# A change to a kernel

A Trainium2 kernel in raw Bass. Each change is traced through the code before it is run; then its result is given, and at the end why.

## The kernel

This version passes the check below. Parts that the changes do not touch are left out, as marked.

~~~python
from contextlib import ExitStack
import concourse.bass as bass
from concourse import mybir
F32 = mybir.dt.float32
F32R = mybir.dt.float32r
I32 = mybir.dt.int32
I16 = mybir.dt.int16
ALU = mybir.AluOpType
ACT = mybir.ActivationFunctionType
AX = mybir.AxisListType.X
ds = bass.ds
P = 128
EPS = 1e-5
HEADS = 8
def build(nc, x, src, dst, W_l, b_l, W_r, gamma0, beta0, Wq, Wk, Wv, gamma1, beta1, out):
    N, D = x.shape
# ... lines 17 to 19 left out
    WINDOWS = -(-N // P)
    LAST = N - (WINDOWS - 1) * P
    WIDTH = D + HEADS
    G = 2
    GE = G * P
    GROUPS = -(-E // GE)
    U = 8
    H = U // 2
    ITERS = -(-(GROUPS + WINDOWS - 1) // U)
    STEPS = ITERS * U
    TCH = -(-(STEPS + U) // P)
    TS = TCH * P
# ... lines 32 to 36 left out
    QB = 4
# ... lines 38 to 46 left out
    def sb(ctx, name, shape, dt=F32):
        return ctx.enter_context(nc.sbuf_tensor(name, shape, dt))
    def pb(ctx, name, shape):
        return ctx.enter_context(nc.psum_tensor(name, shape, F32))
    life = ExitStack()
    def sem(name):
        return life.enter_context(nc.semaphore(name))
    def sems(name, n):
        return [sem(f"{name}{k}") for k in range(n)]
    with life:
        sums = sb(life, "sums", [P, WINDOWS * WIDTH])
        src_t = sb(life, "src_t", [P, TS * G], I32)
        rel_t = sb(life, "rel_t", [P, TS * G])
# ... lines 60 to 66 stand in the diff
        alone_count = sem("alone_count")
        def alone(eng):
            eng.sem_inc(alone_count, 1)
        def window(w, width=D):
            return sums[:, ds(w * WIDTH, width)]
        def nc_block():
            def run(program):
                with nc.Block() as block:
                    program(block)
            return run
        def prepare():
            with ExitStack() as ctx:
# ... lines 79 to 83 left out
                before = sb(ctx, "before", [P, GROUPS])
                cnt = sb(ctx, "cnt", [P, 1])
                pos = sb(ctx, "pos", [P, 1])
                step = sb(ctx, "step", [P, TS])
# ... lines 88 to 95 left out
                rel = sb(ctx, "rel", [P, TCH, GE])
# ... lines 97 to 103 left out
                filled, padded, got_first = sem("filled"), sem("padded"), sem("got_first")
                made, const = sem("made"), sem("const")
                first_f, first_b, counted = sem("first_f"), sem("first_b"), sem("counted")
                summed_b, table_row, cols_ps, cols_sb = sem("summed_b"), sem("table_row"), sem("cols_ps"), sem("cols_sb")
                rows_got, masked, turned, stored = sem("rows_got"), sem("masked"), sem("turned"), sem("stored")
                chain = sem("chain")
                @nc_block()
                def _(block):
# ... lines 112 to 125 left out
                    def _(pool):
                        nc.gpsimd.memset(fill[:, 0, :], 0).then_inc(filled, 1)
                        nc.gpsimd.memset(fill[:, 1, :], WINDOWS * P).then_inc(filled, 1)
                        nc.gpsimd.memset(ident[:, :], 0.0).then_inc(made, 1)
                        nc.gpsimd.memset(ones[:, :], 1.0).then_inc(const, 1)
                        exact = dict(allow_small_or_imprecise_dtypes=True)
                        nc.gpsimd.iota(bound[:, :], pattern=[[0, 1]], base=P, channel_multiplier=P, **exact).then_inc(const, 1)
                        nc.gpsimd.iota(part[:, :], pattern=[[0, 1]], base=0, channel_multiplier=1, **exact).then_inc(const, 1)
                        nc.gpsimd.iota(step[:, :], pattern=[[1, TS]], base=0, channel_multiplier=0, **exact).then_inc(const, 1)
                        nc.gpsimd.iota(lane[:, :], pattern=[[1, P]], base=0, channel_multiplier=0, **exact).then_inc(const, 1)
# ... lines 136 to 142 stand in the diff
                            for k, pad in enumerate((src_pad, dst_pad)):
# ... lines 144 to 150 stand in the diff
                        pe.wait_ge(first_f, 1)
                        nc.tensor.matmul(ps_f[:, 0:GROUPS], ones[0:1, :], first[0:1, :], start=True, stop=True).then_inc(first_b, 1)
                        pe.wait_ge(counted, 1)
                        nc.tensor.matmul(ps_b[:, 0:TS], ones[0:WINDOWS - 1, :], passed[0:WINDOWS - 1, :],
                                         start=True, stop=True).then_inc(summed_b, 1)
                        pe.wait_ge(table_row, 1)
                        for k, row in enumerate((grp_c, win)):
                            for c in range(TCH):
                                last = nc.tensor.matmul(ps_c[:, 2 * (k * TCH + c):2 * (k * TCH + c) + 1],
                                                        row[0:1, c * P:(c + 1) * P], ones[0:1, 0:1], start=True, stop=True)
                        last.then_inc(cols_ps, 1)
                        for n, (table, c) in enumerate((t, c) for t in range(2) for c in range(TCH)):
# ... lines 163 to 167 left out
                            for g in range(G):
                                last = nc.tensor.transpose(ps_t[n % 2][:, g * P:(g + 1) * P],
                                                           given[:, g * P:(g + 1) * P], ident[:, :])
                            last.then_inc(turned, 1)
                    @block.vector
                    def _(dve):
                        done = [0]
                        def then(ins):
                            done[0] += 1
                            ins.then_inc(chain, 1)
                            dve.wait_ge(chain, done[0])
# ... lines 179 to 182 left out
                        then(nc.vector.tensor_scalar(before[:, :], ps_f[:, 0:GROUPS], bound[:, 0:1], None, ALU.is_lt))
                        then(nc.vector.tensor_reduce(cnt[:, :], before[:, :], AX, ALU.add))
                        then(nc.vector.tensor_tensor(pos[:, :], cnt[:, :], part[:, :], ALU.add))
                        nc.vector.tensor_scalar(passed[:, :], step[:, :], pos[:, 0:1], None, ALU.is_ge).then_inc(counted, 1)
                        dve.wait_ge(summed_b, 1)
                        then(nc.vector.tensor_tensor(grp[:, :], step[0:1, :], ps_b[0:1, 0:TS], ALU.subtract))
                        then(nc.vector.tensor_scalar(neg[:, :], grp[:, :], 0.0, None, ALU.is_lt))
                        then(nc.vector.tensor_tensor(win[:, :], ps_b[0:1, 0:TS], neg[:, :], ALU.subtract))
                        then(nc.vector.tensor_scalar(col_t[:, :], win[:, :], float(WIDTH), None, ALU.mult))
# ... lines 192 to 197 stand in the diff
                        then(nc.vector.tensor_tensor(new_t[:, 1:TS], win[:, 1:TS], win[:, 0:TS - 1], ALU.not_equal))
                        dve.wait_ge(cols_ps, 1)
                        then(nc.vector.tensor_copy(grp_col[:, :], ps_c[:, 0:2 * TCH:2]))
                        then(nc.vector.tensor_scalar(win_col[:, :], ps_c[:, 2 * TCH:4 * TCH:2], float(P), None, ALU.mult))
                        dve.sem_inc(cols_sb, 1)
                        dve.wait_ge(rows_got, 16 * 2 * TCH)
                        for c in range(TCH):
                            then(nc.vector.tensor_scalar(rel[:, c, :], eidx[:, 1, c, :], win_col[:, c:c + 1], None, ALU.subtract))
                            then(nc.vector.tensor_scalar(inw[:, c, :], rel[:, c, :], 0.0, None, ALU.is_ge))
# ... lines 207 to 210 left out
                            nc.vector.tensor_tensor(idf[:, c, :], eidx[:, 0, c, :], inw[:, c, :], ALU.add).then_inc(masked, 1)
                        for n, (table, c) in enumerate((t, c) for t in range(2) for c in range(TCH)):
                            dve.wait_ge(turned, n + 1)
                            to = (rel_t, src_t)[table][:, c * P * G:(c + 1) * P * G]
                            nc.vector.tensor_copy(to.rearrange("p (s g) -> p g s", g=G),
                                                  ps_t[n % 2][:, 0:GE].rearrange("p (g s) -> p g s", g=G)).then_inc(stored, 1)
        def dense(layer, given, A_bc=None, C_bc=None):
            M = len(given)
            tag = str(layer)
            with ExitStack() as ctx:
# ... lines 221 to 241 left out
                w_in, w_turned, w_high, w_split, b_in = (sem(n + tag) for n in ("w_in", "w_turned", "w_high", "w_split", "b_in"))
                x_in, t_made, t_sum, normal = sems("x_in" + tag, 2), sem("t_made" + tag), sem("t_sum" + tag), sem("normal" + tag)
                var_ready, dev_ready, shift_ready, h_made = (sem(n + tag) for n in ("var_ready", "dev_ready", "shift_ready", "h_made"))
                q_high = sem("q_high" + tag)
                turned, high, split, made, by_act, by_dve = (
                    sem(n + tag) for n in ("turned", "high", "split", "made", "by_act", "by_dve"))
                kept, stored = sems("kept" + tag, 2), sems("stored" + tag, 2)
# ... lines 249 to 251 left out
                def _(block):
                    @block.sync
                    def _(sp):
                        def load(w, par, n=P):
                            if later(w):
                                sp.wait_ge(t_made if layer else h_made, w - 1)
                            sp.dma_start(x_sb[0:n, par, :], x[ds(w * P, n), :]).then_inc(x_in[par], 16)
# ... lines 259 to 262 left out
                        def store(w, par):
                            sp.wait_ge(by_act, w + 1)
                            sp.wait_ge(by_dve, w + 1)
                            rows = ds(w * P, P)
# ... lines 267 to 312 left out
                    def _(dve):
# ... lines 314 to 325 left out
                        def statistics(w, i, par):
                            at = w * 6
                            def then(ins, k):
                                ins.then_inc(normal, 1)
                                dve.wait_ge(normal, at + k)
# ... lines 331 to 437 left out
                    def _(pe):
                        if not layer:
                            for k in range(M):
                                pe.wait_ge(w_in, 16 * (k + 1))
                                for c in range(KC):
# ... lines 443 to 445 left out
                                    for o in range(KC):
                                        last = nc.tensor.transpose(ps_o[n % 2][0][:, o * P:(o + 1) * P],
                                                                   w_st[:, o, c * P:(c + 1) * P], ident[:, :])
                                    last.then_inc(w_turned, 1)
                            pe.wait_ge(b_in, 16)
                            nc.tensor.matmul(ps_o[0][1][:, :], ones[0:1, :], b_row[0:1, :], start=True, stop=True).then_inc(w_turned, 1)
                        def turn(w, par):
# ... lines 453 to 455 left out
                            for c in range(KC):
                                last = nc.tensor.transpose(ps_t[par][:, c * P:(c + 1) * P], h[:, par, c * P:(c + 1) * P], ident[:, :])
                            last.then_inc(turned, 1)
                        def products(w, par):
# ... lines 460 to 463 left out
                            for k in range(M):
                                for c in range(KC):
                                    hi, lo = (t[:, par, c * P:(c + 1) * P] for t in (hT_hi, hT_lo))
                                    for j, (a, b) in enumerate(((hi, w_hi), (hi, w_lo), (lo, w_hi))):
                                        last = nc.tensor.matmul(ps_o[par][k][:, :], a, b[:, k, c, :],
                                                                start=(c == 0 and j == 0), stop=(c == KC - 1 and j == 2))
                                last.then_inc(made, 1)
# ... lines 471 to 474 left out
                            products(w, w)
                        with pe.Fori(1, PAIRS) as i:
                            for par in range(2):
                                turn(2 * i + par + 1, 1 - par)
                                products(2 * i + par, par)
                        products(WINDOWS - 1, 0)
        def aggregate():
            with ExitStack() as ctx:
# ... lines 483 to 491 stand in the diff
                    def _(act):
                        def stage(i, half):
                            nc.scalar.copy(idx[:, half, :], src_t[:, ds((i * U + half * H) * G, H * G)]).then_inc(staged, 1)
                        for half in range(2):
                            stage(0, half)
                        with act.Fori(0, ITERS) as i:
                            for half in range(2):
                                for u in range(half * H, half * H + H):
                                    act.wait_ge(rows_in[u], (i + 1) * 16 * G)
# ... lines 501 to 503 left out
                    def _(pool):
                        limit = pool.alloc_register("limit0")
                        pool.reg_mov(limit, N - 1)
                        pool.wait_ge(cleared, 1)
                        with pool.Fori(0, ITERS) as i:
                            for u in range(U):
                                if u % H == 0:
                                    pool.wait_ge(staged, i * 2 + u // H + 1)
                                pool.wait_ge(ps_made, i * U + u + 1)
                                alone(pool)
                                for g in range(G):
                                    k = (u % H) * G + g
                                    pool.indirect_dma_start(rows[:, u, g, :], None, y_d[0:N, :],
                                                            bass.IndirectOffsetOnAxis(idx[:, u // H, k:k + 1], 0),
                                                            bounds_check=limit, oob_is_err=False).then_inc(rows_in[u], 16)
# ... lines 519 to 571 stand in the diff
                rd = sb(ctx, "rd", [P, WINDOWS])
                sq = sb(ctx, "sq", [P, NB, D])
                z_in, degrees, added_z, rect, squared, zero1, zero2, summed1, summed2 = (
                    sems("z_in", NB), sem("degrees"), sem("added_z"), sem("rect"), sem("squared"), sem("zero1"), sem("zero2"),
                    sem("summed1"), sem("summed2"))
                @nc_block()
                def _(block):
                    @block.sync
                    def _(sp):
                        def load(w, par):
                            sp.wait_ge(added_z, w + 1)
                            sp.dma_start(z[:, par, :], z_d[ds(w * P, P), :]).then_inc(z_in[par], 16)
# ... lines 584 to 588 left out
                    def _(dve):
# ... lines 590 to 599 left out
                        dve.sem_inc(added_z, NB)
                        def add_z(w, i, par):
                            dve.wait_ge(z_in[par], 16 * (i + 1))
                            alone(dve)
                            nc.vector.scalar_tensor_tensor(window(w), window(w), sums[:, ds(w * WIDTH + D + 1, 1)], z[:, par, :],
                                                           ALU.mult, ALU.add).then_inc(added_z, 1)
                        def add_h(w, n=P):
                            dve.wait_ge(rect, w + 1)
                            nc.vector.tensor_tensor(S1[0:n, :], S1[0:n, :], window(w)[0:n, :], ALU.add).then_inc(summed1, 1)
# ... lines 609 to 621 left out
                    def _(act):
                        def rectify(w):
                            act.wait_ge(added_z, w + NB + 1)
                            alone(act)
                            nc.scalar.activation(window(w), window(w), ACT.Relu).then_inc(rect, 1)
                        def square(w, i, par):
# ... lines 628 to 631 left out
                            nc.scalar.activation(sq[:, par, :], window(w), ACT.Square).then_inc(squared, 1)
# ... lines 633 to 642 left out
                    def _(pool):
                        nc.gpsimd.memset(S2[:, :], 0.0).then_inc(zero2, 1)
                        pool.wait_ge(zero2, 1)
                        def add_square(w, par, n=P):
                            pool.wait_ge(squared, w + 1)
                            nc.gpsimd.tensor_tensor(S2[0:n, :], S2[0:n, :], sq[0:n, par, :], ALU.add).then_inc(summed2, 1)
# ... lines 649 to 663 left out
        def coefficients(tag, gamma, beta, S1, S2, A_bc, C_bc):
            with ExitStack() as ctx:
# ... lines 666 to 669 left out
                gb_in, tot, chain, var_ready, dev_ready = (sem(n + tag) for n in ("gb_in", "tot", "cchain", "bn_var", "bn_dev"))
                @nc_block()
                def _(block):
# ... lines 673 to 677 left out
                    def _(pe):
                        nc.tensor.matmul(ps_s[0][:, :], ones[:, :], S1[:, :], start=True, stop=True).then_inc(tot, 1)
                        nc.tensor.matmul(ps_s[1][:, :], ones[:, :], S2[:, :], start=True, stop=True).then_inc(tot, 1)
                        pe.wait_ge(gb_in, 32)
                        for k in range(2):
                            nc.tensor.matmul(ps_s[2 + k][:, :], ones[0:1, :], gb[0:1, k, :], start=True, stop=True).then_inc(tot, 1)
                    @block.vector
                    def _(dve):
                        done = [0]
                        def then(ins):
                            done[0] += 1
                            ins.then_inc(chain, 1)
                            dve.wait_ge(chain, done[0])
# ... lines 691 to 695 left out
                        nc.vector.tensor_scalar(var[:, :], var[:, :], 0.0, EPS, ALU.max, ALU.add).then_inc(var_ready, 1)
                        dve.wait_ge(dev_ready, 1)
                        then(nc.vector.reciprocal(var[:, :], var[:, :]))
                        dve.wait_ge(tot, 4)
                        then(nc.vector.tensor_tensor(A_bc[:, :], ps_s[2][:, :], var[:, :], ALU.mult))
                        then(nc.vector.tensor_tensor(mu[:, :], mu[:, :], A_bc[:, :], ALU.mult))
                        then(nc.vector.tensor_tensor(C_bc[:, :], ps_s[3][:, :], mu[:, :], ALU.subtract))
                    @block.scalar
                    def _(act):
# ... lines 705 to 711 stand in the diff
                hot = sb(ctx, "hot1", [P, U, G, P])
                hotT = sb(ctx, "hotT", [P, 2, G * P], F32R)
                score = sb(ctx, "score", [P, U, G * HEADS])
                wgt = sb(ctx, "wgt", [P, U, G * HEADS])
                idx = sb(ctx, "idx1", [P, 2, H * G], I32)
# ... lines 717 to 729 stand in the diff
                        return None
                    return s, i + (u + delta) // U, (u + delta) % U
                @nc_block()
                def _(block):
                    def times(eng, at, first, last, held):
                        for t in range(first, 0):
                            at(-1, t + U, held(t, t + 1))
                        regs = held(0, U)
                        for u in range(U):
                            at(0, u, regs)
                        with eng.Fori(1, ITERS - 1) as i:
                            regs = held(i * U, None)
                            for u in range(U):
                                at(i, u, regs)
                        regs = held(STEPS - U, STEPS)
                        for u in range(U):
                            at(ITERS - 1, u, regs)
                        for t in range(STEPS, STEPS + last):
                            at(ITERS, t - STEPS, held(t, t + 1))
                    def no_registers(t0, t1):
                        return None
                    def registers(engine, table, lead, most):
                        def held(t0, t1):
                            if t1 is None:
                                vals = load_values(engine, table, t0 + lead, U, most)
                                return lambda u: vals[u]
                            a, b = max(t0 + lead, 0), min(t1 + lead, STEPS)
                            if a >= b:
                                return None
                            vals = load_values(engine, table, a, b - a, most)
                            return lambda u: vals[u - (a - lead) % U]
                        return held
                    @block.sync
                    def _(sp):
                        def fetch(i, u, regs):
                            s, r = i * U + u, u % QB
                            row, col, new = regs
                            sp.wait_ge(expanded, s + 1)
                            sp.dma_start(q[:, ds(col[u], 2 * D)].bitcast(F32), q_d[ds(row[u], P), :], cond=new[u]).then_inc(q_in[r], 16)
# ... lines 769 to 773 left out
                    @block.gpsimd
                    def _(pool):
                        limit = pool.alloc_register("limit1")
                        pool.reg_mov(limit, N - 1)
                        pool.wait_ge(cleared, 1)
                        with pool.Fori(0, ITERS) as i:
                            for u in range(U):
                                if u % H == 0:
# ... lines 782 to 792 stand in the diff
                                                            bass.IndirectOffsetOnAxis(idx[:, u // H, k:k + 1], 0),
                                                            bounds_check=limit, oob_is_err=False).then_inc(rows_in[u], 16)
                    @block.scalar
                    def _(act):
                        act.sem_inc(copied, 1)
                        def stage(i, half):
                            at = ds((i * U + half * H) * G, H * G)
                            nc.scalar.copy(rel[:, half, :], rel_t[:, at])
                            nc.scalar.copy(idx[:, half, :], src_t[:, at]).then_inc(staged, 1)
                        def copy_hot(s, i, u):
                            act.wait_ge(turned, s + 1)
                            act.wait_ge(expanded, s + 3)
                            nc.scalar.copy(hotT[:, u % 2, :], ps_h[:, 0:G * P]).then_inc(copied, 1)
                        def weigh(s, i, u):
                            act.wait_ge(clipped, s + 1)
                            nc.scalar.activation(wgt[:, u, :], score[:, u, :], ACT.Exp).then_inc(weighed, 1)
                            act.wait_ge(weighed, s + 1)
                            for g in range(G):
                                for h in range(HA):
                                    v = kv[:, u, g, D + h * DH:D + (h + 1) * DH]
                                    last = nc.scalar.mul(v, v, wgt[:, u, g * HEADS + h:g * HEADS + h + 1])
                            last.then_inc(by_act, 1)
                        def restage(i, half):
# ... lines 816 to 821 stand in the diff
                            if step := steps(i, u, -1):
                                weigh(*step)
                            if u == H and (not isinstance(i, int) or 0 <= i < ITERS):
                                restage(i, 0)
                            if u == 0 and (not isinstance(i, int) or 0 < i < ITERS):
                                restage(i - 1, 1)
                            if step := steps(i, u, 2):
                                copy_hot(*step)
                        for half in range(2):
                            stage(0, half)
                        times(act, at, -2, 1, no_registers)
# ... lines 833 to 842 stand in the diff
                            k = kv[:, u, :, 0:D]
                            nc.vector.tensor_tensor(k, k, ps_q[:, :].rearrange("p (g d) -> p g d", g=G), ALU.mult).then_inc(multiplied, 1)
                        def scale(s, i, u):
                            dve.wait_ge(weighed, s + 1)
                            v = kv[:, u, :, D + HA * DH:2 * D].rearrange("p g (h d) -> p g h d", d=DH)
                            w = wgt[:, u, :].rearrange("p (g h) -> p g h", g=G)[:, :, HA:HEADS]
                            nc.vector.tensor_tensor(v, v, w.unsqueeze(3).to_broadcast([P, G, HEADS - HA, DH]), ALU.mult).then_inc(by_dve, 1)
                        def reduce(s, i, u):
                            dve.wait_ge(multiplied, s + 2)
                            nc.vector.tensor_reduce(score[:, u, :].rearrange("p (g h) -> p g h", g=G),
                                                    kv[:, u, :, 0:D].rearrange("p g (h d) -> p g h d", h=HEADS),
                                                    AX, ALU.add).then_inc(reduced, 1)
# ... lines 855 to 883 stand in the diff
                            last.then_inc(turned, 1)
                        def expand(s, i, u, col):
                            pe.wait_ge(copied, s + 2)
                            pe.wait_ge(q_in[u % QB], 16 * (i * (U // QB) + u // QB + 1))
                            pe.wait_ge(multiplied, s + 1)
                            for g in range(G):
                                for k in range(2):
# ... lines 891 to 917 stand in the diff
                sq = sb(ctx, "sq1", [P, NB, D])
                ps_1 = pb(ctx, "ps_1", [P, 512])
                zero2, h_in, inverse, weighted, made, squared, summed1, summed2 = (
                    sem("zeroed_S2"), sems("h_in2", NB), sem("inverse"), sem("weighted"), sem("h_made2"), sem("squared1"),
                    sem("summed1b"), sem("summed2b"))
                @nc_block()
                def _(block):
                    @block.sync
                    def _(sp):
                        def load(w, b):
                            sp.wait_ge(made, w + 1)
                            sp.dma_start(h1[:, b, :], h1_d[ds(w * P, P), :]).then_inc(h_in[b], 16)
# ... lines 930 to 934 left out
                    def _(pool):
                        nc.gpsimd.memset(S2[:, :], 0.0).then_inc(zero2, 1)
                        pool.wait_ge(zero2, 1)
                        def add_square(w, b, n=P):
                            pool.wait_ge(squared, w + 1)
                            nc.gpsimd.tensor_tensor(S2[0:n, :], S2[0:n, :], sq[0:n, b, :], ALU.add).then_inc(summed2, 1)
# ... lines 941 to 946 left out
                    def _(pe):
                        def total(w, n=P):
                            pe.wait_ge(made, w + NB + 1)
                            nc.tensor.matmul(ps_1[:, :], ones[0:n, :], window(w)[0:n, :], start=isinstance(w, int) and w == 0,
                                             stop=isinstance(w, int) and w == WINDOWS - 1).then_inc(summed1, 1)
# ... lines 952 to 958 left out
                    def _(act):
                        def square(w, b):
                            act.wait_ge(made, w + NB + 1)
# ... lines 962 to 964 left out
                            nc.scalar.activation(sq[:, b, :], window(w), ACT.Square).then_inc(squared, 1)
# ... lines 966 to 972 left out
                    def _(dve):
                        dve.sem_inc(made, NB)
                        weights = sums[:, :].rearrange("p (w c) -> p w c", c=WIDTH)[:, :, D:WIDTH]
                        nc.vector.tensor_scalar(weights, weights, 1e-6, None, ALU.add).then_inc(inverse, 1)
# ... lines 977 to 995 left out
        def finish(A_bc, C_bc):
            with ExitStack() as ctx:
# ... lines 998 to 1001 left out
                def _(block):
# ... lines 1003 to 1032 left out
                    def _(dve):
# ... lines 1034 to 1036 left out
                        def add(w, i, b):
                            dve.wait_ge(shifted, w + 1)
                            dve.wait_ge(scaled, w + 1)
                            if not isinstance(i, int) or i:
                                dve.wait_ge(stored[b], 16 * i)
                            nc.vector.tensor_tensor(o[:, b, :], window(w), x1[:, b, :], ALU.add).then_inc(done, 1)
# ... lines 1043 to 1074 left out
~~~

## The check

Each version is built for the chip and then run in the instruction-level simulator with its race detector on. The run must end, and the outputs must be finite and agree with the reference within bounds. A version can fail by a data race, a semaphore race, a deadlock, NaN or inf, wrong values, a read of memory that it has not written, or a refusal by the build. The simulator fills memory that was never written with NaN and refuses most reads of bytes that still belong to an earlier tile.

## Change 1, to the kernel above

~~~diff
--- before.py
+++ after.py
@@ -60,7 +60,9 @@
         col_t = sb(life, "col_t", [1, TS], I16)
         row_t = sb(life, "row_t", [1, TS], I16)
         qcol_t = sb(life, "qcol_t", [1, TS], I16)
+        par_t = sb(life, "par_t", [1, TS], I16)
         new_t = sb(life, "new_t", [1, TS], I16)
+        zero = sb(life, "zero", [1, D], F32R)
         ident = sb(life, "ident", [P, P])
         ones = sb(life, "ones", [P, P])
         lane = sb(life, "lane", [P, P])
@@ -136,7 +138,6 @@
                         pool.wait_ge(made, 1)
                         nc.gpsimd.affine_select(out=ident[:, :], in_=ident[:, :], compare_op=ALU.not_equal, fill=1.0,
                                                 base=0, pattern=[[-1, P]], channel_multiplier=1).then_inc(const, 1)
-                        nc.gpsimd.memset(sums[:, :], 0.0).then_inc(made, 1)
                         pool.wait_ge(padded, 64)
                         pool.wait_ge(cols_sb, 1)
                         for c in range(TCH):
@@ -144,7 +145,6 @@
                                 pool.indirect_dma_start(
                                     eidx[:, k, c, :], None, pad[:, :],
                                     bass.IndirectOffsetOnAxis(grp_col[:, c:c + 1], 0)).then_inc(rows_got, 16)
-                        pool.wait_ge(made, 2)
                     @block.tensor
                     def _(pe):
                         pe.wait_ge(const, 6)
@@ -192,6 +192,9 @@
                         nc.vector.tensor_scalar(grp_c[:, :], grp[:, :], 0.0, float(GROUPS), ALU.max, ALU.min).then_inc(table_row, 1)
                         then(nc.vector.tensor_scalar(row_t[:, :], win[:, :], float(P), None, ALU.mult))
                         then(nc.vector.tensor_copy(qcol_t[:, :], win[:, :]))
+                        then(nc.vector.tensor_scalar(par_t[:, :], qcol_t[:, :], 1, None, ALU.bitwise_and))
+                        then(nc.vector.tensor_scalar(par_t[:, :], par_t[:, :], 1024.0, None, ALU.mult))
+                        then(nc.vector.memset(zero[:, :].bitcast(F32), 0.0))
                         then(nc.vector.tensor_scalar(qcol_t[:, :], qcol_t[:, :], QB - 1, None, ALU.bitwise_and))
                         then(nc.vector.tensor_scalar(qcol_t[:, :], qcol_t[:, :], float(2 * D), None, ALU.mult))
                         then(nc.vector.memset(new_t[:, 0:1], 1))
@@ -483,9 +486,9 @@
                 rows = sb(ctx, "rows", [P, U, G, D])
                 hot = sb(ctx, "hot", [P, 4, G, P])
                 idx = sb(ctx, "idx", [P, 2, H * G], I32)
-                pss = [pb(ctx, f"pss{k}", [P, 1024]) for k in range(4)]
+                pss = pb(ctx, "pss", [P, 2048])
                 cleared, staged, rows_in = sem("cleared"), sem("staged"), sems("rows_in", U)
-                hot_made, ps_made, ps_free = sem("hot_made"), sem("ps_made"), sem("ps_free")
+                hot_made, ps_made, flushed = sem("hot_made"), sem("ps_made"), sem("flushed")
                 @nc_block()
                 def _(block):
                     @block.scalar
@@ -519,53 +522,71 @@
                     @block.vector
                     def _(dve):
                         nc.vector.memset(rows[:, :, :, :], 0.0).then_inc(cleared, 1)
-                        dve.sem_inc(ps_free, 4)
                         def one_hot(i, u):
                             s = i * U + u
                             dve.wait_ge(ps_made, s + U - 3)
                             nc.vector.tensor_tensor(hot[:, u % 4, :, :], lane[:, :].unsqueeze(1).to_broadcast([P, G, P]),
                                                     rel_t[:, ds(s * G, G)].unsqueeze(2).to_broadcast([P, G, P]),
                                                     ALU.is_equal).then_inc(hot_made, 1)
-                        def add(s, u, col):
-                            dve.wait_ge(ps_made, s + U + 1)
-                            dve.wait_ge(ps_free, s + 4)
-                            to = sums[:, ds(col, D + 1)]
-                            nc.vector.tensor_tensor(to, to, pss[u % 4][:, 0:D + 1], ALU.add).then_inc(ps_free, 1)
-                        cols = load_values(mybir.EngineType.DVE, col_t, 0, U, (WINDOWS - 1) * WIDTH)
+                        def flush(s, new):
+                            flush_before(dve, pss, D + 1, s, new, ps_made, U, flushed)
+                        new = load_values(mybir.EngineType.DVE, new_t, 0, U, 1)
                         for u in range(U):
                             one_hot(0, u)
-                            if u >= 2:
-                                add(u - 2, u - 2, cols[u - 2])
+                            if u == 1:
+                                dve.sem_inc(flushed, 1)
+                            elif u:
+                                flush(u - 1, new[u - 1])
                         with dve.Fori(1, ITERS) as i:
-                            cols = load_values(mybir.EngineType.DVE, col_t, i * U - 2, U, (WINDOWS - 1) * WIDTH)
+                            new = load_values(mybir.EngineType.DVE, new_t, i * U - 1, U, 1)
                             for u in range(U):
                                 one_hot(i, u)
-                                add(i * U + u - 2, u + 2, cols[u])
-                        cols = load_values(mybir.EngineType.DVE, col_t, STEPS - 2, 2, (WINDOWS - 1) * WIDTH)
-                        for k in range(2):
-                            add(STEPS - 2 + k, U - 2 + k, cols[k])
+                                flush(i * U + u - 1, new[u])
+                        dve.wait_ge(ps_made, U + STEPS)
+                        flush_last(pss, D + 1, flushed)
                     @block.tensor
                     def _(pe):
                         pe.sem_inc(ps_made, U)
+                        pe.sem_inc(flushed, 1)
                         with pe.Fori(0, ITERS) as i:
+                            par = load_values(mybir.EngineType.PE, par_t, i * U, U, 1024)
+                            new = load_values(mybir.EngineType.PE, new_t, i * U, U, 1)
                             for u in range(U):
                                 s = i * U + u
-                                ps = pss[u % 4]
                                 pe.wait_ge(hot_made, s + 1)
-                                pe.wait_ge(ps_free, s + 1)
+                                open_window(pe, pss, par[u], new[u], s, flushed)
                                 for g in range(G):
-                                    last = nc.tensor.matmul(ps[:, D:D + 2], hot[:, u % 4, g, :], ones[:, 0:2],
-                                                            start=(g == 0), stop=(g == G - 1))
+                                    last = nc.tensor.matmul(pss[:, ds(par[u] + D, 2)], hot[:, u % 4, g, :], ones[:, 0:2],
+                                                            start=False, stop=(g == G - 1), skip_group_check=True)
                                 pe.wait_ge(rows_in[u], (i + 1) * 16 * G)
                                 for g in range(G):
-                                    last = nc.tensor.matmul(ps[:, 0:D], hot[:, u % 4, g, :], rows[:, u, g, :],
-                                                            start=(g == 0), stop=(g == G - 1))
+                                    last = nc.tensor.matmul(pss[:, ds(par[u], D)], hot[:, u % 4, g, :], rows[:, u, g, :],
+                                                            start=False, stop=(g == G - 1), skip_group_check=True)
                                 last.then_inc(ps_made, 1)
         def load_values(engine, table, s, n, most):
             _, values = nc.values_load_multi_w_load_instructions(
                 table[0:1, ds(s, n)], engines=[engine], min_val=0, max_val=most,
                 skip_runtime_bounds_check_because="a step's window is one of 0..WINDOWS-1 by how the tables are made")
             return values
+        def open_window(pe, pss, par, new, s, flushed):
+            pe.wait_ge(flushed, s + 1)
+            with pe.If(new):
+                nc.tensor.matmul(pss[:, ds(par, D)], zero[0:1, 0:P], zero[0:1, :], start=True, stop=False, skip_group_check=True)
+                nc.tensor.matmul(pss[:, ds(par + D, HEADS)], zero[0:1, 0:P], zero[0:1, 0:HEADS], start=True, stop=False, skip_group_check=True)
+        def flush_before(dve, pss, width, s, new, ps_made, lead, flushed):
+            with dve.If(new):
+                [col] = load_values(mybir.EngineType.DVE, col_t, s - 1, 1, (WINDOWS - 1) * WIDTH)
+                [par] = load_values(mybir.EngineType.DVE, par_t, s - 1, 1, 1024)
+                dve.wait_ge(ps_made, s + lead)
+                alone(dve)
+                nc.vector.tensor_copy(sums[:, ds(col, width)], pss[:, ds(par, width)]).then_inc(flushed, 1)
+                dve.wait_ge(flushed, s + 2)
+                alone(dve)
+            with dve.Else():
+                dve.sem_inc(flushed, 1)
+        def flush_last(pss, width, flushed):
+            par = (WINDOWS - 1) % 2 * 1024
+            nc.vector.tensor_copy(window(WINDOWS - 1, width), pss[:, par:par + width]).then_inc(flushed, 1)
         def combine(S1, S2):
             with ExitStack() as ctx:
                 z = sb(ctx, "z_sb", [P, NB, D])
@@ -705,7 +726,7 @@
                         act.wait_ge(var_ready, 1)
                         nc.scalar.activation(var[:, :], var[:, :], ACT.Sqrt).then_inc(dev_ready, 1)
         def attend():
-            HA = 6
+            HA = 5
             with ExitStack() as ctx:
                 kv = sb(ctx, "kv", [P, U, G, 2 * D])
                 q = sb(ctx, "q", [P, QB * 2 * D], F32R)
@@ -717,13 +738,13 @@
                 ps_q = pb(ctx, "ps_q", [P, G * D])
                 rel = sb(ctx, "rel1", [P, 2, H * G])
                 ps_h = pb(ctx, "ps_h", [P, 512])
-                pss = [pb(ctx, f"psa{k}", [P, 1024]) for k in range(2)]
-                cleared, zeroed, staged, rows_in, q_in = sem("cleared1"), sem("zeroed1"), sem("staged1"), sems("rows_in1_", U), sems("q_in", QB)
-                hot_made, turned, copied, expanded, multiplied = (
-                    sem("hot_made1"), sem("hot_turned"), sem("hot_copied"), sem("expanded"), sem("multiplied"))
+                pss = pb(ctx, "psa", [P, 2048])
+                cleared, staged, rows_in, q_in = sem("cleared1"), sem("staged1"), sems("rows_in1_", U), sems("q_in", QB)
+                hot_made, hot_made_1, turned, copied, expanded, multiplied = (
+                    sem("hot_made1"), sem("hot_made1_1"), sem("hot_turned"), sem("hot_copied"), sem("expanded"), sem("multiplied"))
                 reduced, clipped, weighed, by_act, by_dve = (
                     sem("reduced"), sem("clipped"), sem("weighed"), sem("scaled_by_act"), sem("scaled_by_dve"))
-                ps_made, ps_free = sem("ps_made1"), sem("ps_free1")
+                ps_made, flushed = sem("ps_made1"), sem("flushed1")
                 def steps(i, u, delta):
                     s = i * U + u + delta
                     if isinstance(i, int) and not 0 <= s < STEPS:
@@ -782,11 +803,9 @@
                                     pool.wait_ge(staged, i * 2 + u // H + 1)
                                 pool.wait_ge(ps_made, i * U + u + 1)
                                 alone(pool)
-                                for g in range(G):
-                                    k = (u % H) * G + g
-                                    last = nc.gpsimd.tensor_scalar(hot[:, u, g, :], lane[:, :], rel[:, u // H, k:k + 1], None,
-                                                                   ALU.is_equal)
-                                last.then_inc(hot_made, 1)
+                                k = (u % H) * G
+                                nc.gpsimd.tensor_scalar(hot[:, u, 0, :], lane[:, :], rel[:, u // H, k:k + 1], None,
+                                                        ALU.is_equal).then_inc(hot_made, 1)
                                 for g in range(G):
                                     k = (u % H) * G + g
                                     pool.indirect_dma_start(kv[:, u, g, :], None, kv_d[0:N, :],
@@ -816,6 +835,7 @@
                             for u in range(half * H, half * H + H):
                                 act.wait_ge(rows_in[u], 16 * G * (i + 1))
                             act.wait_ge(hot_made, (i * 2 + half + 1) * H)
+                            act.wait_ge(hot_made_1, (i * 2 + half + 1) * H)
                             alone(act)
                             stage(i + 1, half)
                         def at(i, u, regs):
@@ -833,10 +853,12 @@
                     @block.vector
                     def _(dve):
                         nc.vector.memset(kv[:, :, :, :], 0.0).then_inc(cleared, 1)
-                        nc.vector.memset(sums[:, :], 0.0).then_inc(zeroed, 1)
-                        dve.wait_ge(zeroed, 1)
-                        dve.sem_inc(ps_free, 2)
                         dve.sem_inc(multiplied, 1)
+                        def one_hot(s, i, u):
+                            dve.wait_ge(ps_made, s + 1)
+                            dve.wait_ge(staged, (s // H if isinstance(s, int) else i * 2 + u // H) + 1)
+                            nc.vector.tensor_scalar(hot[:, u, 1, :], lane[:, :], rel[:, u // H, (u % H) * G + 1:(u % H) * G + 2],
+                                                    None, ALU.is_equal).then_inc(hot_made_1, 1)
                         def multiply(s, i, u):
                             dve.wait_ge(rows_in[u], 16 * G * (i + 1))
                             dve.wait_ge(expanded, QB + s + 1)
@@ -855,29 +877,35 @@
                         def clip(s, i, u):
                             dve.wait_ge(reduced, s + 1)
                             nc.vector.tensor_scalar(score[:, u, :], score[:, u, :], -5.0, 5.0, ALU.max, ALU.min).then_inc(clipped, 1)
-                        def add(s, i, u, col):
-                            dve.wait_ge(ps_made, s + U + 1)
-                            dve.wait_ge(ps_free, s + 2)
-                            to = sums[:, ds(col, WIDTH)]
-                            nc.vector.tensor_tensor(to, to, pss[u % 2][:, 0:WIDTH], ALU.add).then_inc(ps_free, 1)
-                        def at(i, u, col):
+                        def flush(s, i, u, new):
+                            if isinstance(s, int) and s == 0:
+                                dve.sem_inc(flushed, 1)
+                            else:
+                                flush_before(dve, pss, WIDTH, s, new, ps_made, U, flushed)
+                        def at(i, u, new):
                             if step := steps(i, u, 0):
                                 multiply(*step)
+                            if step := steps(i, u, 3):
+                                one_hot(*step)
                             if step := steps(i, u, -1):
                                 scale(*step)
                             if step := steps(i, u, 0):
                                 reduce(*step)
-                            if step := steps(i, u, -2):
-                                add(*step, col(u))
+                            if step := steps(i, u, -1):
+                                flush(*step, new(u))
                             if step := steps(i, u, 0):
                                 clip(*step)
-                        times(dve, at, 0, 2, registers(mybir.EngineType.DVE, col_t, -2, (WINDOWS - 1) * WIDTH))
+                        times(dve, at, -3, 1, registers(mybir.EngineType.DVE, new_t, -1, 1))
+                        dve.wait_ge(ps_made, U + STEPS)
+                        flush_last(pss, WIDTH, flushed)
                     @block.tensor
                     def _(pe):
                         pe.sem_inc(ps_made, U)
+                        pe.sem_inc(flushed, 1)
                         pe.sem_inc(expanded, QB)
                         def turn(s, i, u):
                             pe.wait_ge(hot_made, s + 1)
+                            pe.wait_ge(hot_made_1, s + 1)
                             pe.wait_ge(copied, s + 1)
                             for g in range(G):
                                 last = nc.tensor.transpose(ps_h[:, g * P:(g + 1) * P], hot[:, u, g, :], ident[:, :])
@@ -891,27 +919,30 @@
                                     last = nc.tensor.matmul(ps_q[:, g * D:(g + 1) * D], hotT[:, u % 2, g * P:(g + 1) * P],
                                                             q[:, ds(col + k * D, D)], start=(k == 0), stop=(k == 1))
                             last.then_inc(expanded, 1)
-                        def total(s, i, u):
-                            ps = pss[u % 2]
-                            pe.wait_ge(ps_free, s + 1)
+                        def total(s, i, u, par, new):
+                            open_window(pe, pss, par, new, s, flushed)
                             pe.wait_ge(weighed, s + 1)
                             for g in range(G):
-                                nc.tensor.matmul(ps[:, D:WIDTH], hot[:, u, g, :], wgt[:, u, g * HEADS:(g + 1) * HEADS],
-                                                 start=(g == 0), stop=(g == G - 1))
+                                nc.tensor.matmul(pss[:, ds(par + D, HEADS)], hot[:, u, g, :], wgt[:, u, g * HEADS:(g + 1) * HEADS],
+                                                 start=False, stop=(g == G - 1), skip_group_check=True)
                             pe.wait_ge(by_act, s + 1)
                             pe.wait_ge(by_dve, s + 1)
                             for g in range(G):
-                                last = nc.tensor.matmul(ps[:, 0:D], hot[:, u, g, :], kv[:, u, g, D:2 * D],
-                                                        start=(g == 0), stop=(g == G - 1))
+                                last = nc.tensor.matmul(pss[:, ds(par, D)], hot[:, u, g, :], kv[:, u, g, D:2 * D],
+                                                        start=False, stop=(g == G - 1), skip_group_check=True)
                             last.then_inc(ps_made, 1)
-                        def at(i, u, col):
+                        def at(i, u, held):
+                            col, par, new = held
                             if step := steps(i, u, -2):
-                                total(*step)
+                                total(*step, par(u), new(u))
                             if step := steps(i, u, 2):
                                 turn(*step)
                             if step := steps(i, u, 1):
                                 expand(*step, col(u))
-                        times(pe, at, -2, 2, registers(mybir.EngineType.PE, qcol_t, 1, (QB - 1) * 2 * D))
+                        ahead = registers(mybir.EngineType.PE, qcol_t, 1, (QB - 1) * 2 * D)
+                        parity = registers(mybir.EngineType.PE, par_t, -2, 1024)
+                        starts = registers(mybir.EngineType.PE, new_t, -2, 1)
+                        times(pe, at, -2, 2, lambda t0, t1: (ahead(t0, t1), parity(t0, t1), starts(t0, t1)))
         def attended(S1, S2):
             with ExitStack() as ctx:
                 h1 = sb(ctx, "h1b", [P, NB, D])
~~~

### Trace

1. The hunks in order:
   - Tables: adds `par_t` (I16) and `zero` (F32R, one row of D).
   - `prepare`, Pool: drops the memset of `sums` and the wait `made` 2.
   - `prepare`, DVE: builds `par_t` and `zero`.
   - `aggregate`: one `pss` [P, 2048] replaces four [P, 1024]. `flushed` replaces `ps_free`, and window accumulation moves into PSUM.
   - New helpers: `open_window`, `flush_before`, `flush_last`.
   - `attend`: HA goes from 6 to 5, and `psa` is one [P, 2048].
   - `attend`: `zeroed` and its memset go. One-hot half 1 moves to DVE with `hot_made_1`, and `restage` and `turn` gain a wait on it.
   - `attend`: `add` becomes `flush`, and PE takes three tables.

2. Geometry. `ps_1[:, :]` of 512 columns takes `window(w)` of width D, so D = 512 and WIDTH = 520. Offset 0 uses banks 0 and 1 of `pss`, offset 1024 uses banks 2 and 3. Columns 0..511 fill one bank and 512..519 start the next, so no matmul crosses a bank. `attend` holds `ps_q` 2 banks, `ps_h` 1 and `psa` 4, which makes 7 of 8.

3. Is `par_t` right? `qcol_t` holds the window when `bitwise_and` 1 reads it. The multiply by 1024.0 gives 0 or 1024, which fits int16. Each op is in `then`, which waits, and the masking by QB-1 comes afterwards. `zero` is written through `bitcast(F32)` in the same chain, in `prepare`, a block before its first reader.

4. Accumulation bits. `open_window` issues `start=True` matmuls of zeros over D columns and over HEADS columns, one per bank. The Trainium skill's PSUM page says the first clears the bits of its whole bank over the written quadrants and then sets those of the named columns. Later `start=False` matmuls therefore add onto zero. All of a window's columns, 0..519, are covered. Alternating groups of the two matmuls sit in separate banks, so neither clears the other.

5. Is every window opened and flushed, now that `sums` is not zeroed? `pos[w] = cnt[w] + w` is strictly increasing, so the passed count rises by at most one per step. If cnt[0] = 0, step 0 has grp -1 and win 0, and step 1 has win 1. No window is skipped. Step 0 has `new_t` = 1 from the memset. Each change at s copies window(s-1), and `flush_last` copies the last one.

6. Is every step flushed in `aggregate`? In the prologue u=1 primes step 0, and u=2..7 flush steps 1..6. Loop i=1, u=0 flushes step 7. The last trip i=ITERS-1, u=7 flushes STEPS-2. Step STEPS-1 has no flush. Should a window begin exactly there, its predecessor would never be copied. That needs GROUPS+WINDOWS-1 to be a multiple of 8 and every group to start before the last window. N and E are not printed. With ordinary sorted edges the last window owns some whole groups, so this is possible but unlikely. `attend` runs `times(dve, at, -3, 1, ...)`, and t = STEPS does flush STEPS-1.

7. PE against flush. At s, PE waits `flushed` >= s+1. The prime gives 1 and flushes 0..s-1 give s, so the wait means exactly those flushes are done. The parity opened at s belonged to window w-2, flushed at some step <= s-1. Flush(s) waits `ps_made` >= s+U, i.e. steps 0..s-1 complete. While DVE copies window w-1, PE may fill w in the other two banks. If w lasts one step, PE at s+1 waits for s+2, which includes the copy. No bank is shared.

8. Can `flushed` be met by the wrong increments? PE adds 1 and DVE adds the rest. In `aggregate`, DVE's step-0 increment follows a wait of only `ps_made` >= 6, satisfied by PE's `sem_inc(ps_made, U)` before PE's increment of `flushed`, so those two increments are unordered. PE's first wait for 1 comes after PE's own increment in its stream, so that one always counts. Value 2 then needs DVE's step 0. An Else increment cannot overtake a copy, because the copy is followed by `dve.wait_ge(flushed, s + 2)`: 1 + s + its own. The logic holds on all orders. A detector that insists on one incrementing engine could still object, and the Trainium skill does not say.

9. Deadlock in `aggregate`? Flush(s-1) follows `one_hot` s and waits for steps up to s-2. PE's step s-2 needs `hot_made` >= s-1 and `flushed` >= s-1, both already posted. It moves.

10. Deadlock in `attend`? DVE at t: `one_hot(t+3)` waits for `ps_made` >= t+4, i.e. steps up to t-5, whose `scale` and flush are behind it. Step 8i+4 runs at t = 8i+1 and needs `staged` 2i+2, from `restage(i-1, 1)` in ACT's t = 8i. That restage wants `hot_made_1` >= 8i, reached at DVE t = 8i-4. Step 8i runs at t = 8i-3 and needs ACT's t = 8i-4, whose `weigh(8i-5)` needs a clip already made. Flush(t-1) needs total(t-2), whose `weigh`, `scale` and `by_act` depend on clip(t-2). There is no cycle.

11. `hot` and `rel` ownership. `hot[:, u, 1, :]` is rewritten after `ps_made` >= s+1, meaning step s-8 is complete. `turn` waits both counters. `restage` waits both before overwriting `rel`. Pool writes half 0 only, so the bytes are disjoint.

12. Register tables. DVE lead -1: the first trip loads 7 values and u=1 takes vals[0]. The last loads from STEPS-U-1. The tail takes one value at STEPS-1. PE lead -2: u=2 takes vals[0], and tail t=STEPS+1 takes vals[0] of STEPS-1. Where `held` gives None, `steps` also gives None. PE now loads 24 values per trip, and the printed lines do not show how many registers are available, so that stays open.

13. HA = 5: ACT scales heads 0..4, DVE scales 5..7 through the same constant. `combine` reads column D+1 of `sums`, which `aggregate` does not write (width D+1 ends at D). Its writer would be in the omitted DVE lines. `attended` reads D:WIDTH, all copied by `attend`. The old memset in `attend` also overwrote everything, so nothing earlier is needed there.

14. Weighing. No certain fault was found. The riskiest new access is PE reopening a PSUM parity after DVE's copy, closed by `pe.wait_ge(flushed, s + 1)`. What remains is the two-engine `flushed`, the unflushed step STEPS-1 in `aggregate`, and register pressure. A pass is the forecast.

Verdict before the run: it passes the check (chance of passing: 68 in 100).

### Result

The version passed the check.

## Why change 1 passed

A near version failed with a semaphore race:

~~~text
SemaphoreRace: PE (I-1643) waits for semaphore $155 flushed >= 10, which can be met by DVE (I-1296) (incremented it to 10) and also by DVE (I-1346) (incremented it to 11): on hardware the wait may pass after either.
~~~

From that version to this one (the hunks that bear on the fault; 8 others are left out):

~~~diff
--- before.py
+++ after.py
@@ -581,4 +581,6 @@
                 alone(dve)
                 nc.vector.tensor_copy(sums[:, ds(col, width)], pss[:, ds(par, width)]).then_inc(flushed, 1)
+                dve.wait_ge(flushed, s + 2)
+                alone(dve)
             with dve.Else():
                 dve.sem_inc(flushed, 1)
~~~

The easiest place to break is `flushed`. PE and DVE prime it, then either the copy in `flush_before` or the `dve.sem_inc(flushed, 1)` under `dve.Else()` raises it. The copy's increment fires when the engine finishes; by the Trainium skill's PSUM page, sequencer instructions wait only for earlier instructions to be dispatched. A later Else increment can therefore arrive while a copy is in flight.

`dve.wait_ge(flushed, s + 2)` after the copy prevents this: two primes, or one prime plus step 0's, give 2, and flush(s) brings the count to s + 2, so DVE goes no further until its copy has counted.

The near version lacks that wait. PE's wait for 10 is the one of step 9. In order, flush(8) makes 10 and flush(9) makes 11; the message says I-1296 or I-1346 can meet the wait. Likely I-1296 is a copy and I-1346 a following increment; the message does not name them. The deciding rule: an increment that a wait did not count, and that could stand in for one that it counted, must be ordered after the wait or after the increments that the wait counted.

Without the line the data in `aggregate` looks exposed only after a window of one step. After a longer window, PE's step s also waits for a `one_hot` that stands behind the earlier copy in VectorE's strict FIFO. After a one-step window that `one_hot` stands before the copy, and the Else increment of flush(s+1) could stand in for the copy's own while it is in flight.

On a chip. No chip run of this version is shown, and a pass in the simulator leaves that open.

The trace in hindsight. The forecast was right. Step 8 decided it: "An Else increment cannot overtake a copy", because of the wait for `s + 2`, the very line the near version lacks. Step 14 credits `pe.wait_ge(flushed, s + 1)`, which also stands in the failing near version and is not enough for the checker. The pass settles step 8's doubt about two engines incrementing `flushed` and step 12's about registers, for this build. Step 6's unflushed STEPS-1 in `aggregate` is still in the passing version and needs GROUPS+WINDOWS-1 to be a multiple of 8 with every group starting before the last window; the pass shows only that these inputs do not expose it. Its "unlikely" was a guess, and step 13's D+1 writer is left out.

To carry over. When one semaphore is raised by an engine instruction in one branch and by a bare `sem_inc` in the other, check that the issuing engine waits for its own engine increment, or executes an explicit drain after that instruction, before it can reach the next `sem_inc`, or that this `sem_inc` is ordered after the wait that counts the engine increment.
